# A change to a kernel

A Trainium2 kernel in raw Bass. Each change is traced through the code before it is run; then its result is given, and at the end why.

## The inputs

From the reference program:

~~~python
kernel_name = 'mk_flamingo_gated_d1_seqx_r8_4bc8f0'
~~~

The reference program's inputs, by name, type and shape:

~~~text
x: float32 [32, 64, 512]
ctx_4096: float32 [32, 64, 512]
g_xattn: float32 [1]
g_ffn: float32 [1]
L0_xattn_Wq: float32 [512, 64]
L0_xattn_Wk: float32 [512, 64]
L0_xattn_Wv: float32 [512, 64]
L0_xattn_Wo: float32 [64, 512]
L0_xattn_bo: float32 [64]
L0_xattn_g: float32 [1, 64, 1]
L0_ffn_gate_qweight: int32 [64, 1376]
L0_ffn_gate_scales: float16 [4, 1376]
L0_ffn_gate_zeros: int32 [4, 172]
L0_ffn_up_qweight: int32 [64, 1376]
L0_ffn_up_scales: float16 [4, 1376]
L0_ffn_up_zeros: int32 [4, 172]
L0_ffn_down_qweight: int32 [172, 512]
L0_ffn_down_scales: float16 [11, 512]
L0_ffn_down_zeros: int32 [11, 64]
~~~

## The kernel

This version passes the check below. Parts that the changes do not touch are left out, as marked.

~~~python
from contextlib import ExitStack
import concourse.bass as bass
from concourse import mybir
F32, F32R, BF16, F16, I32 = (mybir.dt.float32, mybir.dt.float32r, mybir.dt.bfloat16, mybir.dt.float16,
                             mybir.dt.int32)
ALU = mybir.AluOpType
ACT = mybir.ActivationFunctionType
AX = mybir.AxisListType
P = 128
BATCH, C, N = 32, 64, 512
HEADS, DH = 8, 64
O = HEADS * DH
OT = O // P
NT = N // P
PAIRS = BATCH // 2
EPS = 1e-5
INTER, GROUP, PACK = 1376, 128, 8
GH = N // GROUP
IT = (INTER + P - 1) // P
ROWS = BATCH * C
CHUNK = 512
CHUNKS = ROWS // CHUNK
TPC = CHUNK // P
UNITS = IT * CHUNKS
NJ = N // P
XSCALE = 256.0
BANKS = (0, 1, 3, 2)
ACT_BANKS = (0, 1, 3)
# ... lines 29 to 37 stand in the diff
assert IT == DOWNS * (PAIRS // 2 - 2 - GH) + 3
ZW = 16
ZROWS = GH * INTER // PACK // ZW
ZWD = 22
ZROWSD = IT * N // PACK // ZWD
def width(it):
    return min(P, INTER - it * P)
def bank_products(n, nt):
    return NJ * n + (LAST_LOWS if n == UNITS - 1 else BANKS).index(nt) + 1
# ... lines 47 to 50 left out
def moments(pool, stats, work, inv_counts, half_eps, minus_half, step, before):
# ... lines 52 to 61 left out
    tt(work[..., 4:5], stats[..., 1:2], stats[..., 4:5], ALU.subtract)
# ... lines 63 to 67 left out
def layer(nc, x, ctx, g_xattn, wq, wk, wv, wo, bo, g, matrices, g_ffn, out, xall, stats2, ident, w_gu, d_int,
          ek, ekT, xT_hi, xT_lo, scale_T):
    with ExitStack() as st:
        def sb(name, shape, dt=F32):
            return st.enter_context(nc.sbuf_tensor(name, shape, dt))
        def sem(name):
            return st.enter_context(nc.semaphore(name))
# ... lines 75 to 79 left out
        batch_sum = sb("batch_sum", [P, 32])
        minus_half = sb("minus_half", [P, 8])
        ones = sb("ones", [P, 8])
        inv_counts, half_eps = sb("inv_counts", [P, 2]), sb("half_eps", [P, 2])
        bo_col, gate_col, g_col, tanh_col, tanh_ffn = (
            sb(n, [P, 1]) for n in ("bo_col", "gate_col", "g_col", "tanh_col", "tanh_ffn"))
        ctx_raw = sb("ctx_raw", [P, 2, N])
        xn2_more = sb("xn2_more", [P, 2, N])
        xn2 = [xn2_more[:, 0, :], xn2_more[:, 1, :], ctx_raw[:, 0, :], ctx_raw[:, 1, :]]
        y0 = sb("y0", [P, N])
        ysq = sb("ysq", [P, N])
        ss_rows = sb("ss_rows", [P, P])
        ss_sq = sb("ss_sq", [P, 8])
        ss_max = sb("ss_max", [P, 8])
        rn_sq = sb("rn_sq", [P, 8])
        rn_parts = sb("rn_parts", [P, 2, 8], F32R)
        rn_rows = sb("rn_rows", [P, N], F32R)
        spread_batch = sb("spread_batch", [P, P], F32R)
        yn = sb("yn", [P, N])
        ln2_work = sb("ln2_work", [P, PAIRS, 8])
        d_scale_T = sb("d_scale_T", [P, NJ, IT])
        d_factor = sb("d_factor", [P, NJ, IT])
        d_inverse = sb("d_inverse", [P, NJ, IT])
        rescale = sb("rescale", [P, NJ, IT - 1])
        with ExitStack() as attention_only:
            def at(name, shape, dt=F32):
                return attention_only.enter_context(nc.sbuf_tensor(name, shape, dt))
            xs_hi, xs_lo = at("xs_hi", [P, 2, N], F32R), at("xs_lo", [P, 2, N], F32R)
            cs_hi, cs_lo = at("cs_hi", [P, 2, N], F32R), at("cs_lo", [P, 2, N], F32R)
            wqT_hi, wqT_lo = at("wqT_hi", [P, O], F32R), at("wqT_lo", [P, O], F32R)
            wkT_hi, wkT_lo = at("wkT_hi", [P, O], F32R), at("wkT_lo", [P, O], F32R)
            eq = at("eq", [P, 2, OT, 2, N])
            minus_spread = at("minus_spread", [P, OT, P], F32R)
            qmax = at("qmax", [P, NT, 2, C])
            qmax_rows = at("qmax_rows", [P, N], F32R)
            xn = at("xn", [P, N])
# ... lines 116 to 120 left out
            den = at("den", [P, N])
            kctxT = at("kctxT", [P, O])
            spread = at("spread", [P, OT, P], F32R)
            rden_rows = at("rden_rows", [P, N], F32R)
# ... lines 125 to 137 left out
            zero_words = at("zero_words", [P, ZWD], I32)
            zero_ints = at("zero_ints", [P, ZWD, PACK], I32)
            zero_plus = at("zero_plus", [P, ZWD * PACK], BF16)
        s_rows16 = zero[0:2 * GH + IT, 0:INTER].bitcast(F16)
        s_rows = packed[0:2 * GH + IT, :].bitcast(F32)
        acc = sb("acc", [P, 2, 2, CHUNK])
        act_gate = sb("act_gate", [P, CHUNK])
        inter = sb("inter", [P, 2, CHUNK])
# ... lines 146 to 151 stand in the diff
        small = [st.enter_context(nc.psum_tensor(f"small{i}", [P, 512], F32)) for i in range(2)]
        k_pairs = [k_pair, act_pair]
        drain_ring = [k_pair[:, 0, :], k_pair[:, 1, :], act_pair[:, 0, :], act_pair[:, 1, :]]
        wq_ps, wk_ps, wo_ps = act_pair[:, 0, :], act_pair[:, 1, :], small[0][:, :]
        f_ps = [small[0][:, :], small[1][:, :]]
        z_bank = drain_ring
        gu_bank = [dve_pair[:, 0, :], dve_pair[:, 1, :], small[0][:, :]]
        wq_in, wk_in, wvo_in, small_in = (sem(n) for n in ("wq_in", "wk_in", "wvo_in", "small_in"))
        pool_consts, dve_consts = sem("pool_consts"), sem("dve_consts")
        weights_T, wT_ready, fold_mm, fold_ready = (sem(n) for n in ("weights_T", "wT_ready", "fold_mm", "fold_ready"))
        gate_parts, spread_made = sem("gate_parts"), sem("spread_made")
        wT_hi_ready, wT_lo_ready = sem("wT_hi_ready"), sem("wT_lo_ready")
        rden_step, norm_step, ss_bounded, bn2_done, yn_ready, rn_mm = (
            sem(n) for n in ("rden_step", "norm_step", "ss_bounded", "bn2_done", "yn_ready", "rn_mm"))
        loaded = [sem("loaded_even"), sem("loaded_odd")]
        ln_stats, first_moments, pool_step, rstd_ready, xn_ready = (
            sem(n) for n in ("ln_stats", "first_moments", "pool_step", "rstd_ready", "xn_ready"))
        x_hi, x_lo, c_hi, c_lo = (sem(n) for n in ("x_hi", "x_lo", "c_hi", "c_lo"))
        t_mm, k_mm, q_mm, kt_mm, b_mm = (sem(n) for n in ("t_mm", "k_mm", "q_mm", "kt_mm", "b_mm"))
        t_max, k_max, k_exp, kt_evac, q_exp, q_norm = (
            sem(n) for n in ("t_max", "k_max", "k_exp", "kt_evac", "q_exp", "q_norm"))
        d_mm, a_mm, m_mm, qmaxT_mm, ct_mm, f_mm, ss_mm = (
            sem(n) for n in ("d_mm", "a_mm", "m_mm", "qmaxT_mm", "ct_mm", "f_mm", "ss_mm"))
        d_evac, a_evac, m_evac, qmaxT_evac, ct_evac, y_evac, ss_evac = (
            sem(n) for n in ("d_evac", "a_evac", "m_evac", "qmaxT_evac", "ct_evac", "y_evac", "ss_evac"))
        kinv_ready, rden_ready, rn_ready, x1_done = (
            sem(n) for n in ("kinv_ready", "rden_ready", "rn_ready", "x1_done"))
        den_spread, rden_gathered, ss_spread, rn_gathered = (
            sem(n) for n in ("den_spread", "rden_gathered", "ss_spread", "rn_gathered"))
        scales_in, s_cast, sT_mm, sT_ready = sem("scales_in"), sem("s_cast"), sem("sT_mm"), sem("sT_ready")
        ln2_step, ln2_late, xn2_ready, xT_mm, xT_hi_ready, xT_lo_ready = (
            sem(n) for n in ("ln2_step", "ln2_late", "xn2_ready", "xT_mm", "xT_hi_ready", "xT_lo_ready"))
        zeros_in, packed_in = sem("zeros_in"), sem("packed_in")
        nib, w_int = sem("nib"), sem("w_int")
        zwords_in, zints_ready, zplus_ready, zplus_out = (
            sem(n) for n in ("zwords_in", "zints_ready", "zplus_ready", "zplus_out"))
        tanh_ready, ident16_made = sem("tanh_ready"), sem("ident16_made")
        factor_step, rescale_ready = sem("factor_step"), sem("rescale_ready")
# ... lines 190 to 196 stand in the diff
            if kind < 2:
# ... lines 198 to 210 stand in the diff
        def last_rows(nt):
            return xall[:, PAIRS - TPC:PAIRS, nt * P:(nt + 1) * P]
        def summed(eng, n, nt):
            last = n - UNITS + 2
            if last >= 0 and nt in ((3, 2), (0, 2))[last]:
                eng.wait_ge(z_dve, UNITS - 2 + 2 * last + ((3, 2), (0, 2))[last].index(nt) + 1)
            elif last >= 0:
                eng.wait_ge(z_act, 3 * (UNITS - 2) + 2 * last + ((0, 1), (3, 1))[last].index(nt) + 1)
            elif nt == 2:
                eng.wait_ge(z_dve, n + 1)
            else:
                eng.wait_ge(z_act, 3 * n + ACT_BANKS.index(nt) + 1)
# ... lines 223 to 241 left out
        def _(sp):
            def load(p, par):
                sp.dma_start(xall[:, p, :], x_rows[p]).then_inc(loaded[par], 16)
# ... lines 245 to 254 left out
            sp.dma_start(tanh_ffn[:, :], row(g_ffn).to_broadcast([P, 1])).then_inc(small_in, 16)
# ... lines 256 to 278 left out
            def step(p, par, project, combine, residual, following=None, more=True):
# ... lines 280 to 288 left out
                if residual:
                    r2 = p - 2
                    sp.wait_ge(ss_evac, r2 + 1)
# ... lines 292 to 314 left out
            with sp.Fori(2, GH) as i:
# ... lines 316 to 319 left out
            with sp.Fori(GH + 1, PAIRS // 2 - 1) as i:
                step(2 * i, 0, True, True, True, following=(2, DOWNS * i - DOWNS * (GH + 1) + 2, 2))
                step(2 * i + 1, 1, True, True, True, following=(2, DOWNS * i - DOWNS * GH, 2))
            step(PAIRS - 2, 0, True, True, True, following=(2, IT - 1, 1), more=False)
            step(PAIRS - 1, 1, True, True, True, more=False)
            sp.wait_ge(w_int, PAIRS - 2)
            for m in range(2):
                sp.dma_start(s_rows16[m * GH:(m + 1) * GH, :], matrices[m][1]).then_inc(scales_in, 16)
            sp.dma_start(s_rows16[2 * GH:2 * GH + IT, 0:N], matrices[2][1]).then_inc(scales_in, 16)
# ... lines 329 to 337 stand in the diff
            sp.wait_ge(columns_out, 1)
            store_columns(0)
            sp.wait_ge(plain_out, 1)
            store_columns(3)
            sp.wait_ge(columns_out, 2)
            store_columns(1)
            sp.wait_ge(columns_out, 3)
            store_columns(2)
            sp.wait_ge(stored, 16 * PAIRS)
        @block.gpsimd
        def _(pool):
# ... lines 349 to 358 left out
            def inverse_norm(r):
# ... lines 360 to 364 left out
                pool.tensor_tensor(rn_parts[:, 1, :], rn_sq[:, :], rn_parts[:, 0, :].bitcast(F32),
                                   ALU.subtract).then_inc(rn_ready, 1)
                pool.wait_ge(rn_ready, 2 * r + 2)
            def ctx_low(p, par):
                pool.wait_ge(c_hi, p + 1)
                pool.tensor_tensor(cs_lo[:, par, :], ctx_raw[:, par, :], cs_hi[:, par, :].bitcast(F32),
                                   ALU.subtract).then_inc(c_lo, 1)
            def x_low(p, par):
                pool.wait_ge(x_hi, p + 1)
                pool.tensor_tensor(xs_lo[:, par, :], xn[:, :], xs_hi[:, par, :].bitcast(F32),
                                   ALU.subtract).then_inc(x_lo, 1)
            def step(p, par, residual, following=True):
# ... lines 377 to 379 left out
                elif following:
# ... lines 381 to 390 left out
            then(pool.memset(inv_counts[:, 1:2], 1.0 / N))
# ... lines 392 to 425 left out
            with pool.Fori(1, PAIRS // 2 - 1) as i:
# ... lines 427 to 443 left out
            def ffn_normalised(k):
                if k >= 4:
                    pool.wait_ge(xT_mm, k - 3)
                pool.tensor_scalar(xn2[k % 4], xall[:, k, :], ln2_work[:, k, 0:1], ln2_work[:, k, 6:7],
                                   ALU.subtract, ALU.mult).then_inc(xn2_ready, 1)
# ... lines 449 to 451 left out
            def late_residual(k):
                pool.wait_ge(yn_ready, k + 1)
                pool.tensor_tensor(xall[:, k, :], xall[:, k, :], yn[:, :], ALU.add).then_inc(x1_done, 1)
# ... lines 455 to 460 left out
                    pool.wait_ge(in_lo_ready, n - 1)
                pool.tensor_tensor(inter[0:w, n % 2, :], act_gate[0:w, :], acc[0:w, n % 2, 1, :],
                                   ALU.mult).then_inc(inter_ready, 1)
            def low_part(n):
                w = width(n % IT)
                pool.wait_ge(in_hi_ready, n + 1)
                if n >= 2:
# ... lines 468 to 473 stand in the diff
            step(PAIRS - 1, 1, True, False)
            pool.wait_ge(ct_mm, 2 * PAIRS)
            ffn_normalised(2)
            ffn_normalised(3)
            second_moments(1)
            ffn_normalised(4)
            ffn_normalised(5)
            ffn_normalised(6)
            step(PAIRS, 0, True, False)
            ffn_normalised(7)
            for n in range(UNITS):
                if n:
                    activated(n - 1)
                if n == 4:
# ... lines 488 to 493 stand in the diff
                    late_residual(PAIRS - 1)
                if n == 5:
                    late_deviation(PAIRS - 2)
                if n == 10:
                    late_deviation(PAIRS - 1)
            pool.wait_ge(inter_ready, UNITS)
            pool.wait_ge(plain_scaled_rows, 1)
            pool.tensor_tensor(last_rows(NJ - 1), last_rows(NJ - 1), act_gate[:, :].rearrange("r (t n) -> r t n", t=TPC),
# ... lines 502 to 505 left out
        def _(act):
# ... lines 507 to 509 left out
            def ctx_high(p, i, par):
                act.wait_ge(loaded[par], 32 * (i + 1))
                act.activation(cs_hi[:, par, :], ctx_raw[:, par, :], ACT.Copy).then_inc(c_hi, 1)
            def x_high(p, par):
                act.wait_ge(xn_ready, p + 1)
                act.activation(xs_hi[:, par, :], xn[:, :], ACT.Copy).then_inc(x_hi, 1)
            ctx_high(0, 0, 0)
            act.wait_ge(weights_T, 1)
            act.activation(wqT_hi[:, :], wq_ps, ACT.Copy).then_inc(wT_hi_ready, 1)
            x_high(0, 0)
            act.wait_ge(weights_T, 2)
            act.activation(wkT_hi[:, :], wk_ps, ACT.Copy, scale=-1.0).then_inc(wT_hi_ready, 1)
            act.wait_ge(weights_T, 3)
            act.activation(woT[:, :, :].rearrange("p t c -> p (t c)"), wo_ps[:, 0:OT * C], ACT.Copy).then_inc(wT_ready, 1)
            def masks():
                act.wait_ge(pool_consts, HEAD_MASKS)
                act.activation(minus_spread[:, :, :], head_of_row[:, :, :], ACT.Copy, scale=-1.0).then_inc(wT_ready, 1)
            def gates():
                act.wait_ge(pool_consts, POOL_CONSTS)
                act.activation(spread_batch[:, :], batch_of_row[:, :], ACT.Copy).then_inc(wT_ready, 1)
                act.wait_ge(small_in, 16 * 6)
                act.activation(tanh_col[:, :], tanh_col[:, :], ACT.Tanh).then_inc(gate_parts, 1)
                act.activation(tanh_ffn[:, :], tanh_ffn[:, :], ACT.Tanh).then_inc(tanh_ready, 1)
            def step(p, i, par, project, combine, residual, last=False, drain=False):
# ... lines 534 to 542 left out
                def k_transposed(t, back=0):
                    act.wait_ge(kt_mm, 4 * (p - back) + t + 1)
                    act.activation(ekT[:, t, :, :], act_pair[:, :, :], ACT.Copy).then_inc(kt_evac, 1)
# ... lines 546 to 548 left out
                def denominators():
                    act.wait_ge(d_mm, r + 1)
                    act.activation(den[:, :], small[0][:, :], ACT.Copy).then_inc(d_evac, 1)
                def outputs():
                    act.wait_ge(f_mm, r)
                    act.activation(y0[:, :], small[1][:, :], ACT.Identity, bias=bo_col[:, 0:1]).then_inc(y_evac, 1)
                    act.activation(ysq[:, :], small[1][:, :], ACT.Square, bias=bo_col[:, 0:1]).then_inc(y_evac, 1)
                def context():
                    act.wait_ge(a_mm, r + 1)
                    act.activation(kctxT[:, :], small[0][:, :], ACT.Copy).then_inc(a_evac, 1)
                def squared_norms():
                    act.wait_ge(ss_mm, r)
                    act.activation(ss_rows[:, :], small[1][:, 0:P], ACT.Copy).then_inc(ss_evac, 1)
                if drain and combine:
# ... lines 563 to 567 left out
                    act.activation(s_rows[:, 0:N], s_rows16[:, 0:N], ACT.Copy).then_inc(s_cast, 1)
                    act.activation(s_rows[0:2 * GH, N:INTER], s_rows16[0:2 * GH, N:INTER], ACT.Copy).then_inc(s_cast, 1)
# ... lines 570 to 579 left out
                    sT = drain_ring[3]
                    both = sT[:, 0:NJ * (2 * GH + IT)].rearrange("p (i c) -> p i c", c=2 * GH + IT)
                    rest = sT[:, NJ * IT:NJ * IT + 2 * GH * IT].rearrange("p (i c) -> p i c", c=2 * GH)
                    act.activation(scale_T[:, 0:NJ, :], both[:, :, 0:2 * GH], ACT.Copy, scale=1.0 / XSCALE).then_inc(sT_ready, 1)
                    act.activation(d_scale_T[:, :, :], both[:, :, 2 * GH:], ACT.Copy).then_inc(sT_ready, 1)
                    act.activation(scale_T[:, NJ:IT - 1, :], rest[:, NJ:IT - 1, :], ACT.Copy,
                                   scale=1.0 / XSCALE).then_inc(sT_ready, 1)
                    last_w = width(IT - 1)
                    act.activation(scale_T[0:last_w, IT - 1, :], rest[0:last_w, IT - 1, :], ACT.Copy,
# ... lines 589 to 593 left out
                if drain:
                    act.wait_ge(yn_ready, r - 1)
                    outputs()
                    return
                def q_maxima():
                    act.wait_ge(qmaxT_mm, p + 1)
                    act.activation(qmax_rows[:, :].rearrange("h (t e j) -> h e t j", t=NT, e=2),
                                   dve_pair[:, :, 0:NT * C].rearrange("h e (t j) -> h e t j", t=NT),
                                   ACT.Copy).then_inc(qmaxT_evac, 1)
# ... lines 603 to 648 left out
            def transposed(k):
                act.wait_ge(xT_mm, k + 1)
                act.activation(xT_hi[:, :, k * P:(k + 1) * P], xT_bank(k).rearrange("k (g r) -> k g r", g=GH),
                               ACT.Copy).then_inc(xT_hi_ready, 1)
# ... lines 653 to 656 left out
            with act.Fori(2, PAIRS // 2 - 1) as i:
# ... lines 658 to 662 left out
            def open_sum(n, m):
# ... lines 664 to 668 left out
                elif n >= 2:
                    act.wait_ge(inter_ready, n - 1)
                act.activation(acc[0:w, n % 2, m, :], gu_bank[(8 * n + m) % 3][0:w, :], ACT.Copy,
# ... lines 672 to 678 left out
            def high_part(n):
                w = width(n % IT)
                act.wait_ge(inter_ready, n + 1)
                if n >= 2:
                    act.wait_ge(z_mm, NJ * (n - 2) + 1)
                act.activation(in_hi[0:w, n % 2, :], inter[0:w, n % 2, :], ACT.Copy).then_inc(in_hi_ready, 1)
            def bank_scaled(n, nt):
                if n < 0:
                    return
                j, it = divmod(n, IT)
                act.wait_ge(z_mm, bank_products(n, nt))
                if n == 0:
                    act.wait_ge(rescale_ready, 1)
                if it < IT - 1:
# ... lines 693 to 715 stand in the diff
                    transposed(7)
                if n == 1:
                    step(PAIRS + 1, PAIRS // 2, 1, False, False, True, drain=True)
                if n == 2:
                    act.wait_ge(ss_mm, PAIRS)
                    act.activation(ss_rows[:, :], small[1][:, 0:P], ACT.Copy).then_inc(ss_evac, 1)
                bank_scaled(n - 2, 0)
# ... lines 723 to 726 left out
                if n == 2:
                    act.activation(ident16[:, :], ident[:, :], ACT.Copy).then_inc(ident16_made, 1)
                if n in NORMALISED_IN:
                    ffn_normalised(NORMALISED_IN.index(n) + 2 * TPC)
            silu(UNITS - 1)
            bank_scaled(UNITS - 2, 0)
            high_part(UNITS - 1)
            bank_scaled(UNITS - 2, 1)
            bank_scaled(UNITS - 1, 3)
# ... lines 736 to 742 stand in the diff
        def _(pe):
            pe.wait_ge(pool_consts, 2)
            for _ in range(9):
                pe.matmul(small[1][:, 0:P], ident[:, :], ident[:, :], start=True, stop=True)
            pe.wait_ge(wq_in, 32)
            for t in range(OT):
                last = pe.transpose(wq_ps[:, t * P:(t + 1) * P], wq_sb[:, t, :, :].rearrange("p a c -> p (a c)"), ident[:, :])
# ... lines 750 to 766 left out
            def scales_transposed():
                pe.wait_ge(s_cast, 2)
                for it in range(IT):
                    w = width(it)
                    rows = 2 * GH + (IT if it < NJ else 0)
                    first = it * (2 * GH + IT) if it < NJ else NJ * IT + it * 2 * GH
                    last = pe.transpose(drain_ring[3][0:w, first:first + rows], s_rows[0:rows, it * P:it * P + w],
                                        ident[0:rows, 0:rows])
                last.then_inc(sT_mm, 1)
# ... lines 776 to 789 stand in the diff
                for g in range(GH):
                    last = pe.transpose(xT_bank(k)[:, g * P:(g + 1) * P], xn2[k % 4][:, g * P:(g + 1) * P], ident[:, :])
                last.then_inc(xT_mm, 1)
            def last_output(t):
                if t == 0:
                    pe.wait_ge(m_evac, PAIRS)
                    pe.wait_ge(ss_evac, PAIRS - 1)
                pe.wait_ge(q_norm, 4 * (PAIRS - 1) + t + 1)
                for b in range(2):
                    last = pe.matmul(small[1][half(b), :], fold[:, b * OT + t, :], eq[:, (PAIRS - 1) % 2, t, b, :],
                                     start=(t == 0), stop=(t == OT - 1))
                if t == OT - 1:
                    last.then_inc(f_mm, 1)
            def last_squared_norms():
                pe.wait_ge(y_evac, 2 * PAIRS)
                for q in range(4):
                    last = pe.matmul(small[1][32 * q:32 * q + 32, 0:P], batch_sum[:, :], ysq[:, q * P:(q + 1) * P],
                                     start=True, stop=True)
                last.then_inc(ss_mm, 1)
# ... lines 809 to 815 stand in the diff
            def step(p, i, par, project, combine, residual, drain=False):
                r = p - 1
                qpar = 1 - par
                def t_logits(t, ahead=0):
                    if not project:
                        return
                    q, qp = p + ahead, (1 - par if ahead else par)
                    if t == 0:
# ... lines 824 to 826 left out
                        elif ahead:
# ... lines 828 to 836 left out
                def k_logits(t):
# ... lines 838 to 845 left out
                    elif t == 1:
# ... lines 847 to 855 left out
                def output(t):
                    if not residual:
                        return
                    if t == 0:
                        pe.wait_ge(q_norm, 4 * r)
                        pe.wait_ge(m_evac, r)
                        if at_least(p, 3):
                            pe.wait_ge(yn_ready, r - 1)
                        pe.wait_ge(ct_evac, 2 * r + 2)
                    for b in range(2):
                        last = pe.matmul(small[1][half(b), :], fold[:, k_slot(b, t), :], eq[:, par, t, b, :],
# ... lines 867 to 869 left out
                def denominators():
# ... lines 871 to 873 left out
                    if at_least(p, 3):
                        pe.wait_ge(yn_ready, r - 1)
# ... lines 876 to 879 left out
                    for tt in range(2):
                        for grp in range(4):
                            b, t = grp // 2, 2 * (grp % 2) + tt
                            last = pe.matmul(small[0][32 * grp:32 * grp + 32, :], head_sum[:, tt, :], eq[:, qpar, t, b, :],
                                             start=(tt == 0), stop=(tt == 1))
                    last.then_inc(d_mm, 1)
                def context(t):
# ... lines 887 to 890 left out
                    elif t == 0:
# ... lines 892 to 895 left out
                    for b in range(2):
                        heads = ekT[:, t, :, b * OT * DH:(b + 1) * OT * DH].rearrange("n e (t d) -> n t e d", d=DH)
                        last = pe.matmul(small[0][half(b), :].rearrange("c (t e d) -> c t e d", t=OT, e=2),
# ... lines 899 to 901 left out
                def squared_norms():
# ... lines 903 to 905 left out
                    for q in range(4):
                        if q == 3 and project:
                            pe.wait_ge(t_max, 4 * p + 4)
                        last = pe.matmul(small[1][32 * q:32 * q + 32, 0:P], batch_sum[:, :], ysq[:, q * P:(q + 1) * P],
# ... lines 910 to 922 left out
                def fold_context():
# ... lines 924 to 926 left out
                    for b in range(2):
                        for t in range(OT):
                            if b and t == OT - 1 and project:
                                pe.wait_ge(k_exp, 8 * p + 8)
                            for e in range(2):
                                last = pe.matmul(small[0][half(e), k_slot(b, t) * C:(k_slot(b, t) + 1) * C],
# ... lines 933 to 975 left out
                def k_transposed(t, back=0):
# ... lines 977 to 981 left out
                    elif not combine:
# ... lines 983 to 989 left out
                def ctx_transposed(b):
# ... lines 991 to 995 left out
                    elif b:
                        pe.wait_ge(m_evac, r + 1)
                    elif residual:
                        pe.wait_ge(ss_evac, r)
                    else:
                        pe.wait_ge(ct_evac, 2 * r + 2)
                    for t in range(NT):
                        last = pe.transpose(small[1 - b][:, t * C:(t + 1) * C], ctx_raw[half(b), par, t * P:(t + 1) * P],
                                            ident[half(b), half(b)])
                    last.then_inc(ct_mm, 1)
                def spread_inverse_norm():
# ... lines 1007 to 1012 left out
                    pe.matmul(small[0][:, :], spread_batch[0:C, :], rn_rows[0:C, :], start=True, stop=True).then_inc(rn_mm, 1)
                if drain:
                    denominators()
                    ffn_input(0)
                    ffn_input(1)
# ... lines 1018 to 1025 left out
                    ffn_input(2)
# ... lines 1027 to 1032 left out
                    ffn_input(3)
# ... lines 1034 to 1036 left out
                    ffn_input(4)
# ... lines 1038 to 1143 left out
            step(2, 1, 0, True, True, True)
            step(3, 1, 1, True, True, True)
            with pe.Fori(2, PAIRS // 2) as i:
                step(2 * i, i, 0, True, True, True)
                step(2 * i + 1, i, 1, True, True, True)
            step(PAIRS, PAIRS // 2, 0, False, True, True, drain=True)
            def gate_up(n, job):
                j, it = divmod(n, IT)
# ... lines 1152 to 1159 stand in the diff
                    if job_was < 2:
                        pe.wait_ge(s0_done, 2 * n_was + job_was + 1)
                    else:
                        pe.wait_ge(acc_done, sums_done(n_was, job_was))
                lhsT = w_gu[:, m, g, it * P:it * P + w]
                rows = slice(j * CHUNK, (j + 1) * CHUNK)
                pe.matmul(gu_bank[count % 3][0:w, :], lhsT, xT_hi[:, g, rows], start=True, stop=False)
                pe.matmul(gu_bank[count % 3][0:w, :], lhsT, xT_lo[:, g, rows], start=False, stop=True).then_inc(gu_mm, 1)
            def high_product(n, nt):
# ... lines 1169 to 1172 left out
                if n == 0 and nt == 0:
                    pe.wait_ge(xT_lo_ready, 2 * TPC)
                    pe.wait_ge(yn_ready, PAIRS - 1)
                elif n:
                    summed(pe, n - 1, nt)
                pe.matmul(z_bank[nt], d_int[0:w, it, nt * P:(nt + 1) * P], in_hi[0:w, n % 2, :], start=it == 0, stop=False,
                          skip_group_check=True)
            def low_product(n, nt):
                it = n % IT
                w = width(it)
                if nt == (LAST_LOWS[0] if n == UNITS - 1 else 0):
# ... lines 1184 to 1205 stand in the diff
                for t in range(TPC):
                    last = pe.transpose(y_columns(nt)[:, t, :], yT16[:, nt, t * P:(t + 1) * P], ident16[:, :])
                last.then_inc(yT_mm, 1)
            def rest_of_attention(it, job):
                if it == 0 and job in (1, 3, 5):
                    ffn_input(5 + job // 2)
                if it == 0 and job == 4:
# ... lines 1213 to 1220 stand in the diff
                j, it = divmod(n, IT)
                for job in range(8):
                    gate_up(n, job)
                    if n >= 2 and job < NJ:
# ... lines 1225 to 1234 stand in the diff
            high_product(UNITS - 2, 2)
            low_product(UNITS - 2, 2)
            for nt in (0, 3, 1):
                high_product(UNITS - 1, nt)
            for nt in LAST_LOWS[0:3]:
                low_product(UNITS - 1, nt)
            high_product(UNITS - 1, 2)
            low_product(UNITS - 1, 2)
            for nt in COLUMNS:
                columns_transposed(nt)
        @block.vector
        def _(dve):
            def layernorm_stats(p, i, par):
# ... lines 1248 to 1250 left out
                dve.bn_stats(stats[:, :], xall[:, p, :]).then_inc(ln_stats, 1)
            def layernorm_apply(p):
# ... lines 1253 to 1255 left out
                dve.tensor_scalar(xn[:, :], xall[:, p, :], ln_work[:, 0:1], ln_work[:, 7:8], ALU.subtract,
                                  ALU.mult).then_inc(xn_ready, 1)
            def query_weights_low():
                dve.wait_ge(wT_hi_ready, 1)
                dve.scalar_tensor_tensor(out=wqT_lo[:, :], in0=wq_ps, scalar=1.0, in1=wqT_hi[:, :].bitcast(F32),
                                         op0=ALU.mult, op1=ALU.subtract).then_inc(wT_lo_ready, 1)
# ... lines 1262 to 1283 left out
            dve.scalar_tensor_tensor(out=wkT_lo[:, :], in0=wk_ps, scalar=-1.0, in1=wkT_hi[:, :].bitcast(F32), op0=ALU.mult,
                                     op1=ALU.subtract).then_inc(wT_lo_ready, 1)
# ... lines 1286 to 1308 left out
            def less_zero(p, kind, k, count, part):
# ... lines 1310 to 1323 left out
                ins = dve.tensor_tensor(out, packed[0:rows, piece].unsqueeze(1), zero[0:rows, piece].unsqueeze(1), ALU.subtract)
# ... lines 1325 to 1329 left out
            def normed_output(r2):
                dve.wait_ge(rn_mm, r2 + 1)
                dve.wait_ge(y_evac, 2 * (r2 + 1))
                bank = rn_bank(r2) if isinstance(r2, int) else small[0][:, :]
                dve.tensor_tensor(yn[:, :], y0[:, :], bank, ALU.mult).then_inc(yn_ready, 1)
            def normed_and_gated(r2):
# ... lines 1336 to 1338 left out
                dve.scalar_tensor_tensor(out=yn[:, :], in0=rn_bank(r2), scalar=gate_col[:, 0:1], in1=y0[:, :],
                                         op0=ALU.mult, op1=ALU.mult).then_inc(yn_ready, 1)
            def gated(r2):
                dve.wait_ge(yn_ready, r2 + 1)
                dve.scalar_tensor_tensor(out=xall[:, r2, :], in0=yn[:, :], scalar=gate_col[:, 0:1],
                                         in1=xall[:, r2, :], op0=ALU.mult, op1=ALU.add).then_inc(x1_done, 1)
            def second_stats(r2):
                dve.wait_ge(x1_done, r2 + 1)
                dve.bn_stats(stats2[:, r2, :], xall[:, r2, :]).then_inc(bn2_done, 1)
# ... lines 1348 to 1357 left out
            def ffn_low(k):
                cols = slice(k * P, (k + 1) * P)
                if k == 0:
                    dve.wait_ge(a_mm, PAIRS)
                dve.wait_ge(xT_hi_ready, k + 1)
                dve.tensor_tensor(xT_lo[:, :, cols], xT_bank(k).rearrange("k (g r) -> k g r", g=GH),
                                  xT_hi[:, :, cols], ALU.subtract).then_inc(xT_lo_ready, 1)
# ... lines 1365 to 1375 left out
            def step(p, i, par, project, combine, residual, last=False, weights=None, drain=False):
                first = isinstance(p, int) and p == 0
                r, r2 = p - 1, p - 2
                def folded():
                    dve.wait_ge(m_mm, r + 1)
                    dve.wait_ge(kinv_ready, r + 1)
                    dve.tensor_tensor(fold[:, :, :], small[0][:, :].rearrange("o (s c) -> o s c", c=C),
# ... lines 1383 to 1395 left out
                def reciprocals():
# ... lines 1397 to 1403 left out
                    dve.tensor_tensor(rden_parts[:, 1, :], rden[:, :], rden_parts[:, 0, :].bitcast(F32),
                                      ALU.subtract).then_inc(rden_ready, 1)
                def context_rows(b):
                    dve.wait_ge(ct_mm, 2 * p + 2 - b)
                    dve.tensor_copy(ctxT[:, :, half(b)],
                                    small[1 - b][:, 0:NT * C].rearrange("n (t c) -> n t c", t=NT)).then_inc(ct_evac, 1)
# ... lines 1410 to 1469 left out
                if drain:
# ... lines 1471 to 1476 left out
                    ffn_low(0)
                    normalise(2)
                    bound_norms(r2)
                    ffn_low(1)
                    normalise(3)
                    ffn_low(2)
                    ffn_low(3)
                    ffn_low(4)
# ... lines 1485 to 1506 left out
            with dve.Fori(2, GH + 1) as i:
                step(2 * i, i, 0, True, True, True, weights=(0, i - 1, 1))
                step(2 * i + 1, i, 1, True, True, True, weights=(1, i - 1, 1))
            with dve.Fori(GH + 1, PAIRS // 2 - 1) as i:
# ... lines 1511 to 1533 left out
            def last_low_part():
                n, w = UNITS - 1, width(IT - 1)
                dve.wait_ge(in_hi_ready, n + 1)
                dve.wait_ge(z_mm, NJ * (n - 1))
                dve.tensor_tensor(in_lo[0:w, n % 2, :], inter[0:w, n % 2, :], in_hi[0:w, n % 2, :].bitcast(F32),
                                  ALU.subtract).then_inc(in_lo_ready, 1)
            def bank_scaled(n, nt):
                if n < 0:
                    return
                j, it = divmod(n, IT)
                dve.wait_ge(z_mm, bank_products(n, nt))
                if n == 0:
                    dve.wait_ge(rescale_ready, 1)
                if it < IT - 1:
# ... lines 1548 to 1563 stand in the diff
                if it == 0 and job in (4, 6):
                    ffn_low(3 + job // 2)
                if it == 0 and job == 7:
                    normed_and_gated(PAIRS - 2)
                if it == 1 and job == 2:
                    ffn_low(7)
                if it == 4 and job == 4:
                    second_stats(PAIRS - 2)
                    late_moments(PAIRS - 2)
                if it == 3 and job == 7:
                    bound_norms(PAIRS - 1)
                if it == 6 and job == 7:
                    late_factors(PAIRS - 2)
                if it == 6 and job == 4:
                    normed_and_gated(PAIRS - 1)
                if it == 9 and job == 4:
                    second_stats(PAIRS - 1)
# ... lines 1581 to 1595 stand in the diff
            bank_scaled(UNITS - 3, 2)
            last_activated()
            bank_scaled(UNITS - 2, 3)
            last_low_part()
            bank_scaled(UNITS - 2, 2)
            bank_scaled(UNITS - 1, 0)
            bank_scaled(UNITS - 1, 2)
            last_columns(0)
# ... lines 1604 to 1608 left out
def build(nc, x, ctx, g_xattn, g_ffn, wq, wk, wv, wo, bo, g, gate_q, gate_s, gate_z, up_q, up_s, up_z, down_q, down_s,
          down_z, out):
    with ExitStack() as st:
        xall = st.enter_context(nc.sbuf_tensor("xall", [P, PAIRS, N], F32))
# ... lines 1613 to 1615 left out
        d_int = st.enter_context(nc.sbuf_tensor("d_int", [P, IT, N], F32R))
        ek = st.enter_context(nc.sbuf_tensor("ek", [P, 2, OT, N], F32))
        ekT = st.enter_context(nc.sbuf_tensor("ekT", [P, NT, 2, O], F32))
        xT_hi, xT_lo = (t[:, :, :, :].rearrange("p a b c -> p (a b c)").bitcast(F16).rearrange("p (g r) -> p g r", g=GH)
# ... lines 1620 to 1622 left out
        layer(nc, x, ctx, g_xattn, wq, wk, wv, wo, bo, g, (gate, up, down), g_ffn, out, xall, stats2, ident, w_gu, d_int,
              ek, ekT, xT_hi, xT_lo, scale_T)
def kernel(**inputs):
# ... lines 1626 to 1634 left out
    out = nc.dram_tensor("out_x", (BATCH, C, N), F32, kind="ExternalOutput").ap()
    build(nc, *args, out)
    return run_bass_kernel_spmd(nc, [arrays], core_ids=[0]).results[0]["out_x"]
~~~

## The check

Each version is built for the chip and then run in the instruction-level simulator with its race detector on. The run must end, and the outputs must be finite and agree with the reference within bounds. A version can fail by a data race, a semaphore race, a deadlock, NaN or inf, wrong values, a read of memory that it has not written, or a refusal by the build. The simulator fills memory that was never written with NaN and refuses most reads of bytes that still belong to an earlier tile.

## Change 1, to the kernel above

~~~diff
--- before.py
+++ after.py
@@ -29,9 +29,8 @@
 LAST_LOWS = (3, 0, 1, 2)
 COLUMNS = (3, 0, 1, 2)
 NO_SCALE = 1e-20
-LATE_UNITS = (2, 4, 7, 9, 11, 18, 20, 22)
-NORMALISED_IN = (1, 3, 5, 8, 10, 13, 19, 21)
-LATE_BEFORE_ROWS = 5
+NORMALISED_IN = (1, 3, 5, 8, 10, 18, 19, 21)
+TURNED_FIRST = 13
 HEAD_MASKS, POOL_CONSTS = 13, 25
 DVE_CONSTS = 6
 DOWNS = 4
@@ -146,6 +145,8 @@
         in_hi, in_lo = sb("in_hi", [P, 2, CHUNK], F32R), sb("in_lo", [P, 2, CHUNK], F32R)
         ident16 = sb("ident16", [P, P], F16)
         yT16 = sb("yT16", [P, NJ, CHUNK], F16)
+        y16 = sb("y16", [P, TPC, N], F16)
+        x16_hi, x16_lo = sb("x16_hi", [P, 2, N], F16), sb("x16_lo", [P, 2, N], F16)
         zeros_plus = [nc.dram_tensor(f"zeros_plus{m}", shape, BF16, kind="Internal").ap()
                       for m, shape in enumerate(((GH, INTER), (GH, INTER), (IT, N)))]
         dve_pair, k_pair, act_pair = (st.enter_context(nc.psum_tensor(f"pair{i}", [P, 2, 512], F32)) for i in range(3))
@@ -190,7 +191,8 @@
         gu_mm, s0_done, acc_done, gs_ready, inter_ready, in_hi_ready, in_lo_ready = (
             sem(n) for n in ("gu_mm", "s0_done", "acc_done", "gs_ready", "inter_ready", "in_hi_ready", "in_lo_ready"))
         z_mm, z_act, z_dve, yT_mm = (sem(n) for n in ("z_mm", "z_act", "z_dve", "yT_mm"))
-        out_ready, stored = sem("out_ready"), sem("stored")
+        out_ready, stored, y_turned = sem("out_ready"), sem("stored"), sem("y_turned")
+        x16_hi_ready, x16_lo_ready, x_turned = sem("x16_hi_ready"), sem("x16_lo_ready"), sem("x_turned")
         plain_scaled_rows, plain_out, columns_out = sem("plain_scaled_rows"), sem("plain_out"), sem("columns_out")
         ln2_parts = [(0, PAIRS - 4), (PAIRS - 4, 2)]
         def unpacked_in(p, kind):
@@ -198,13 +200,11 @@
                 return 16 * (p - 1)
             return 16 * (2 * GH + 2 * (p - 1 - 2 * GH) - (1 if isinstance(p, int) and p == PAIRS - 1 else 0))
         def late_input(n):
-            return LATE_UNITS.index(n) + 2 * TPC if n in LATE_UNITS else None
+            return NORMALISED_IN.index(n - 1) + 2 * TPC if n - 1 in NORMALISED_IN else None
         def rn_bank(r2):
             return z_bank[0] if r2 == PAIRS - 2 else small[1 if r2 == PAIRS - 1 else 0][:, :]
         def xT_bank(k):
-            return drain_ring[k % 4] if k < 2 * TPC else small[1][:, :]
-        def y_rows():
-            return small[1][:, :].bitcast(F16)[:, 0:N]
+            return drain_ring[k % 4]
         def y_columns(nt):
             bank = small[1][:, :] if nt == NJ - 1 else gu_bank[nt]
             return bank.bitcast(F16)[:, 0:N].rearrange("r (t n) -> r t n", t=TPC)
@@ -329,9 +329,27 @@
             step(PAIRS, 0, False, True, True)
             step(PAIRS + 1, 1, False, False, True)
             out_rows = out.rearrange("(p two) c n -> p (two c) n", two=2)
-            with sp.Fori(0, PAIRS - TPC) as tile:
-                sp.wait_ge(out_ready, tile + 1)
-                sp.dma_start(out_rows[tile], xall[:, tile, :]).then_inc(stored, 16)
+            def input_turned(k):
+                sp.wait_ge(x16_hi_ready, k - 2 * TPC + 1)
+                sp.dma_start(xT_hi[:, :, k * P:(k + 1) * P], x16_hi[:, k % 2, :], transpose=True).then_inc(x_turned, 16)
+                sp.wait_ge(x16_lo_ready, k - 2 * TPC + 1)
+                sp.dma_start(xT_lo[:, :, k * P:(k + 1) * P], x16_lo[:, k % 2, :], transpose=True).then_inc(x_turned, 16)
+            def rows_turned(j):
+                for nt in BANKS:
+                    summed(sp, IT * j + IT - 1, nt)
+                    if j and nt == BANKS[0]:
+                        sp.wait_ge(out_ready, TPC * j)
+                    sp.dma_start(y16[:, :, nt * P:(nt + 1) * P], yT16[:, nt, :], transpose=True).then_inc(y_turned, 16)
+            for k in range(2 * TPC, TURNED_FIRST):
+                input_turned(k)
+            for j in range(CHUNKS - 1):
+                rows_turned(j)
+                for tile in range(TPC * j, TPC * (j + 1)):
+                    sp.wait_ge(out_ready, tile + 1)
+                    sp.dma_start(out_rows[tile], xall[:, tile, :]).then_inc(stored, 16)
+                if j == 0:
+                    for k in range(TURNED_FIRST, PAIRS):
+                        input_turned(k)
             def store_columns(nt):
                 sp.dma_start(out_rows[PAIRS - TPC:PAIRS, :, nt * P:(nt + 1) * P].rearrange("t r n -> r t n"),
                              last_rows(nt)).then_inc(stored, 16)
@@ -468,6 +486,12 @@
                     pool.wait_ge(z_mm, NJ * (n - 1))
                 pool.tensor_tensor(in_lo[0:w, n % 2, :], inter[0:w, n % 2, :], in_hi[0:w, n % 2, :].bitcast(F32),
                                    ALU.subtract).then_inc(in_lo_ready, 1)
+            def input_low(k):
+                pool.wait_ge(x16_hi_ready, k - 2 * TPC + 1)
+                if k >= 2 * TPC + 2:
+                    pool.wait_ge(x_turned, 32 * (k - 2 * TPC - 1))
+                pool.tensor_tensor(x16_lo[:, k % 2, :], xn2[k % 4], x16_hi[:, k % 2, :],
+                                   ALU.subtract).then_inc(x16_lo_ready, 1)
             second_moments(0)
             ffn_normalised(0)
             ffn_normalised(1)
@@ -488,6 +512,8 @@
                     step(PAIRS + 1, 1, True, False)
                 if n:
                     low_part(n - 1)
+                if late_input(n):
+                    input_low(late_input(n))
                 if n == 1:
                     late_residual(PAIRS - 2)
                 if n == 7:
@@ -693,23 +719,31 @@
                     act.activation(z_bank[nt], z_bank[nt], ACT.Copy, scale=rescale[:, nt, it:it + 1]).then_inc(z_act, 1)
                     return
                 if j:
-                    act.wait_ge(yT_mm, TPC * j)
+                    act.wait_ge(y_turned, 16 * NJ * j)
                 act.activation(yT16[:, nt, :], z_bank[nt], ACT.Copy, scale=d_factor[:, nt, it:it + 1]).then_inc(z_act, 1)
             def ffn_normalised(k):
                 if k < PAIRS - 2:
                     act.wait_ge(ln2_step, 22)
                 else:
                     act.wait_ge(ln2_late, 4 * (k - PAIRS + 2) + 4)
-                act.wait_ge(xT_mm, k - 3)
+                if k < 3 * TPC:
+                    act.wait_ge(xT_mm, k - 3)
+                else:
+                    act.wait_ge(x16_lo_ready, k - 3 * TPC + 1)
                 act.activation(xn2[k % 4], xall[:, k, :], ACT.Identity, bias=ln2_work[:, k, 5:6],
                                scale=ln2_work[:, k, 6:7]).then_inc(xn2_ready, 1)
+            def input_high(k):
+                act.wait_ge(xn2_ready, k + 1)
+                if k >= 2 * TPC + 2:
+                    act.wait_ge(x_turned, 32 * (k - 2 * TPC - 1))
+                act.activation(x16_hi[:, k % 2, :], xn2[k % 4], ACT.Copy).then_inc(x16_hi_ready, 1)
             for n in range(UNITS):
                 open_sum(n, 0)
                 open_sum(n, 1)
                 if n:
                     silu(n - 1)
-                if late_input(n - 1):
-                    transposed(late_input(n - 1))
+                if late_input(n):
+                    input_high(late_input(n))
                 if n == 0:
                     transposed(5)
                     transposed(6)
@@ -736,7 +770,7 @@
             bank_scaled(UNITS - 1, 1)
             act.wait_ge(tanh_ready, 1)
             act.wait_ge(inter_ready, UNITS)
-            act.wait_ge(yT_mm, TPC * (CHUNKS - 1) + 1)
+            act.wait_ge(yT_mm, 1)
             act.activation(act_gate[:, :].rearrange("r (t n) -> r t n", t=TPC), y_columns(NJ - 1), ACT.Copy,
                            scale=tanh_ffn[:, 0:1]).then_inc(plain_scaled_rows, 1)
         @block.tensor
@@ -776,14 +810,6 @@
             def ffn_input(k):
                 if k == 3:
                     pe.wait_ge(sT_ready, 4)
-                elif k == 2 * TPC:
-                    pe.wait_ge(ss_evac, PAIRS)
-                elif k == 2 * TPC + 2:
-                    pe.wait_ge(yn_ready, PAIRS)
-                elif k == 2 * TPC + LATE_BEFORE_ROWS:
-                    pe.wait_ge(out_ready, TPC)
-                elif k > 2 * TPC:
-                    pe.wait_ge(xT_lo_ready, k)
                 elif k >= 4:
                     pe.wait_ge(xT_lo_ready, k - 3)
                 pe.wait_ge(xn2_ready, k + 1)
@@ -809,7 +835,7 @@
             def late_inverse_norm(r2):
                 pe.wait_ge(rn_gathered, 32 * (r2 + 1))
                 if r2 == PAIRS - 1:
-                    pe.wait_ge(xT_lo_ready, 2 * TPC + 2)
+                    pe.wait_ge(ss_evac, PAIRS)
                 else:
                     pe.wait_ge(xT_lo_ready, TPC + 1)
                 pe.matmul(rn_bank(r2), spread_batch[0:C, :], rn_rows[0:C, :], start=True, stop=True).then_inc(rn_mm, 1)
@@ -1152,8 +1178,10 @@
                 w, (g, m) = width(it), divmod(job, 2)
                 if n == 0 and job == 0:
                     pe.wait_ge(w_int, PAIRS - 2)
-                if it == 0 and job == 0:
+                if it == 0 and job == 0 and j < 2:
                     pe.wait_ge(xT_lo_ready, TPC * (j + 1))
+                elif it == 0 and job == 0:
+                    pe.wait_ge(x_turned, 32 * TPC * (j - 1))
                 count = 8 * n + job
                 if count >= 3:
                     n_was, job_was = divmod(count - 3, 8)
@@ -1184,22 +1212,10 @@
                     pe.wait_ge(in_lo_ready, n + 1)
                 pe.matmul(z_bank[nt], d_int[0:w, it, nt * P:(nt + 1) * P], in_lo[0:w, n % 2, :], start=False,
                           stop=True, skip_group_check=True).then_inc(z_mm, 1)
-            def rows_transposed(j, t):
-                if t or j:
-                    pe.wait_ge(out_ready, TPC * j + t)
-                elif t == 0:
-                    pe.wait_ge(ident16_made, 1)
-                    pe.wait_ge(xT_lo_ready, 2 * TPC + LATE_BEFORE_ROWS)
-                if t == 0 and j == 1:
-                    pe.wait_ge(xT_lo_ready, PAIRS)
-                for nt in BANKS:
-                    if t == 0:
-                        summed(pe, IT * j + IT - 1, nt)
-                    last = pe.transpose(y_rows()[:, nt * P:(nt + 1) * P], yT16[:, nt, t * P:(t + 1) * P], ident16[:, :])
-                last.then_inc(yT_mm, 1)
             def columns_transposed(nt):
                 if nt == NJ - 1:
-                    pe.wait_ge(out_ready, PAIRS - TPC)
+                    pe.wait_ge(ident16_made, 1)
+                    pe.wait_ge(yn_ready, PAIRS)
                 else:
                     pe.wait_ge(acc_done, 6 * UNITS)
                 summed(pe, UNITS - 1, nt)
@@ -1213,8 +1229,6 @@
                     late_inverse_norm(PAIRS - 2)
                 if it == 2 and job == 2:
                     last_squared_norms()
-                if late_input(it) and job == 7:
-                    ffn_input(late_input(it))
                 if it == 6 and job == 1:
                     late_inverse_norm(PAIRS - 1)
             for n in range(UNITS):
@@ -1225,10 +1239,8 @@
                         high_product(n - 2, BANKS[job])
                     elif n >= 2:
                         low_product(n - 2, BANKS[job - NJ])
-                    if n <= LATE_UNITS[-1]:
+                    if n < IT:
                         rest_of_attention(n, job)
-                    if j and job == 1 and 3 <= it < 3 + TPC:
-                        rows_transposed(j - 1, it - 3)
             for product in (high_product, low_product):
                 for nt in (0, 1, 3):
                     product(UNITS - 2, nt)
@@ -1548,16 +1560,16 @@
                     dve.tensor_scalar(z_bank[nt], z_bank[nt], rescale[:, nt, it:it + 1], None, ALU.mult).then_inc(z_dve, 1)
                     return
                 if j:
-                    dve.wait_ge(yT_mm, TPC * j)
+                    dve.wait_ge(y_turned, 16 * NJ * j)
                 dve.tensor_scalar(yT16[:, nt, :], z_bank[nt], d_factor[:, nt, it:it + 1], None, ALU.mult).then_inc(z_dve, 1)
             def fed_forward(j, t):
                 tile = TPC * j + t
                 dve.wait_ge(tanh_ready, 1)
-                dve.wait_ge(yT_mm, tile + 1)
-                dve.scalar_tensor_tensor(out=xall[:, tile, :], in0=y_rows(), scalar=tanh_ffn[:, 0:1],
+                dve.wait_ge(y_turned, 16 * NJ * (j + 1))
+                dve.scalar_tensor_tensor(out=xall[:, tile, :], in0=y16[:, t, :], scalar=tanh_ffn[:, 0:1],
                                          in1=xall[:, tile, :], op0=ALU.mult, op1=ALU.add).then_inc(out_ready, 1)
             def last_columns(nt):
-                dve.wait_ge(yT_mm, TPC * (CHUNKS - 1) + COLUMNS.index(nt) + 1)
+                dve.wait_ge(yT_mm, COLUMNS.index(nt) + 1)
                 dve.scalar_tensor_tensor(out=last_rows(nt), in0=y_columns(nt), scalar=tanh_ffn[:, 0:1],
                                          in1=last_rows(nt), op0=ALU.mult, op1=ALU.add).then_inc(columns_out, 1)
             def rest_of_attention(it, job):
@@ -1581,15 +1593,13 @@
                     late_moments(PAIRS - 1)
                 if it == 12 and job == 7:
                     late_factors(PAIRS - 1)
-                if late_input(it - 1) and job == 4:
-                    ffn_low(late_input(it - 1))
             for n in range(UNITS):
                 j, it = divmod(n, IT)
                 bank_scaled(n - 3, 2)
                 for job in range(8):
                     if job >= 2:
                         add_group(n, job)
-                    if n <= LATE_UNITS[-1] + 1:
+                    if n <= 12:
                         rest_of_attention(n, job)
                     if j and job == GH and 3 <= it < 3 + TPC:
                         fed_forward(j - 1, it - 3)
~~~

### Trace

1. Hunks, in order.
- Constants: `LATE_UNITS` and `LATE_BEFORE_ROWS` go; `NORMALISED_IN = (1,3,5,8,10,18,19,21)`; `TURNED_FIRST = 13`.
- SBUF: `y16`, `x16_hi`, `x16_lo`, all F16.
- Semaphores: `y_turned`, `x16_hi_ready`, `x16_lo_ready`, `x_turned`.
- Helpers: `late_input` derives from `NORMALISED_IN`; `xT_bank` uses only `drain_ring`; `y_rows` goes.
- SP: `input_turned` and `rows_turned` issue DMA transposes; the store loop is unrolled by chunk.
- Pool: `input_low(k)` writes `x16_lo`.
- ACT: `input_high(k)` writes `x16_hi`; the `xn2` slot wait and the `yT16` reuse wait change; the final `yT_mm` wait becomes 1.
- PE: `ffn_input` for k >= 8, `rows_transposed` and their calls go; `late_inverse_norm`, `gate_up` and `columns_transposed` waits change.
- DVE: `yT16` reuse and `fed_forward` wait on `y_turned`; late `ffn_low` goes; the attention bound becomes `n <= 12`.

2. Constants. IT = ceil(1376/128) = 11, CHUNKS = 2048/512 = 4, UNITS = 44, TPC = 4, PAIRS = 16. `late_input(n)` gives n=2→8, 4→9, 6→10, 9→11, 11→12, 19→13, 20→14, 22→15. All are nonzero, so `if late_input(n)` works.

3. Space. `y16` is 4096 bytes per partition and the two x16 buffers 2048 each. They are allocated after `attention_only` closes, behind acc 8192, act_gate 2048, inter 4096, in_hi/in_lo 8192, ident16 256 and yT16 4096 = 26880. They end at 35072 from the start of that region. The attention buffers before `eq` take 24576 and `eq` 32768, so the new ones lie inside `eq[:, 0]`. Is that half still read? Pair 14 uses it, in the PE drain step. `last_output` uses `eq[:, (PAIRS - 1) % 2]`, the other half. ACT passes `wait_ge(f_mm, r)` in its drain work before n=2, and Pool and SP follow ACT through `x16_hi_ready`. No overlap remains, and the peak footprint is not raised by these.

4. Transpose operands. `x16_hi[:, k % 2, :]` is [128, 512] F16 and the destination [128, 4, 128] F16 in SBUF. `y16[:, :, nt*P:(nt+1)*P]` receives `yT16[:, nt, :]`: element [r,t,c] comes from [c, 128t+r], the same mapping as the removed PE transposes. The Trainium skill's DMA page wants HWDGE, a 2-byte dtype, SBUF destination, partitions a multiple of 16 and 32-byte alignment; slot strides are 1024 bytes and column starts multiples of 256. All are issued from SP, so there is one transposing stream. These operands satisfy the stated rules.

5. `xn2` slots. ACT writes k=8..11 after `xT_mm >= 5..8`, and PE still transposes k=0..7, so `xT_mm` reaches 8. For k=12, `x16_lo_ready >= 1` means Pool finished reading slot 0 for k=8; ACT's own read came earlier and Pool waited for its completion. At k=15 the wait is 4, for k=11. Could ACT's increment of `xn2_ready` stand in for Pool's eighth? ACT did `transposed(7)` at n=0, which needs `xT_mm >= 8`, hence all eight Pool tiles. Closed.

6. Deadlock at n=6 on ACT? `input_high(10)` waits `x_turned >= 32`. SP reaches `input_turned(8)` after `step(PAIRS + 1, ...)`, whose Pool partner runs at n=4 and whose DVE `bound_norms(PAIRS - 1)` runs at n=3. None needs ACT n=6 from the printed lines. Then k=8 hi and lo are available from n=2. For k=13, SP has first to finish chunk 0 stores, which need `fed_forward(0, t)` at DVE n=14..17; ACT produces k=13 only at n=19. ACT's k=15 wait of 192 needs k=8..13, issued by then. No cycle.

7. `y_turned`. `rows_turned(0)` gives 4 × 16 = 64. Could chunk 1's increments meet a wait for 64? SP must pass `summed(sp, 21, nt)` first; its first bank 0 comes from ACT `bank_scaled(21, 0)`, which waits `y_turned >= 64`. So all chunk 0 increments have landed before any chunk 1 transpose is issued. The same holds for 128 and 192. `y16` reuse waits `out_ready >= 4j` before the first DMA. Closed.

8. `x_turned`. SP runs k=8..12 with only these waits:
`sp.wait_ge(x16_hi_ready, k - 2 * TPC + 1)` and `sp.wait_ge(x16_lo_ready, k - 2 * TPC + 1)`.
Each k adds 16 for hi and 16 for lo on the single `x_turned`. ACT at k=10 waits `x_turned >= 32 * (10 - 9) = 32` and then overwrites `x16_hi[:, 0, :]`, the source of k=8 hi. Is k=9 kept back until that wait has passed? `x16_hi[:, 1, :]` for k=9 is written by ACT at n=4 with no `x_turned` wait, and `x16_hi_ready` becomes 2. SP may then issue k=9 hi while k=8's DMAs are in flight; k=9 lo follows when Pool runs `input_low(9)`. Up to 64 counts may be outstanding before ACT's wait for 32.

9. Can queue order rescue it? The Trainium skill's DMA page states that completion is not FIFO per issuing engine and that two in-flight DMAs sharing a semaphore can fill one another's count. Thus k=8 lo plus k=9 hi, or partial engine counts, can supply 32 while k=8 hi is still reading. The wait does not identify its increments, and the overwrite of slot 0 is then unordered too. SP never waits on `x_turned`, so no printed line orders these increments.

10. The fault repeats. k=12's slot wait is 96 while k=11 can be in flight. By contrast chunk 3's 256 is the grand total, 8 × 32, and is sound. Pool's copies of the wait, `32 * (k - 2 * TPC - 1)`, have the same weakness. Existing loads are split as `loaded_even` and `loaded_odd`, whereas this stream has two slots and one semaphore.

11. Remaining PSUM places. `small[1]` now holds squared norms, then `rn_bank(15)` after `ss_evac >= 16`, then `y_columns(3)` after `yn_ready >= 16`. `yT_mm` starts at zero for the four column transposes: 1..4 match `COLUMNS.index(nt) + 1` and ACT's wait of 1. `ident16_made` is now awaited there. PE attention calls run to n=10 and DVE to n=12, covering `it == 12`. All close.

12. Ranking: first met is ACT's `x_turned >= 32` at n=6, which k=9's increments can satisfy in place of k=8's. Values may still come out right in an orderly run, so the detector's semaphore finding is the expected failure, with the data race on `x16_hi` as its consequence. The remaining doubt is whether the simulator orders same-queue DMA completions. Forecast: semaphore race.

Verdict before the run: it fails with a semaphore race (chance of passing: 27 in 100).

### Result

The version failed with a semaphore race.

~~~text
SemaphoreRace: Activation (I-1901) waits for semaphore $202 x_turned >= 32, which can be met by SP (I-502) (incremented it to 16), SP (I-504) (incremented it to 32) and also by SP (I-506) (incremented it to 48), SP (I-508) (incremented it to 64): on hardware the wait may pass after either.
~~~

## Trying a fix

Steps 8 to 10 found it: SP I-506 and I-508 are k=9's two transposes, able to meet Activation I-1901's `x_turned >= 32` for k=8. The repair can order each pair after the previous pair's landing; one SP wait covers ACT, Pool and PE together.

~~~diff
--- before.py
+++ after.py
@@ -331,4 +331,6 @@
             out_rows = out.rearrange("(p two) c n -> p (two c) n", two=2)
             def input_turned(k):
+                if k > 2 * TPC:
+                    sp.wait_ge(x_turned, 32 * (k - 2 * TPC))
                 sp.wait_ge(x16_hi_ready, k - 2 * TPC + 1)
                 sp.dma_start(xT_hi[:, :, k * P:(k + 1) * P], x16_hi[:, k % 2, :], transpose=True).then_inc(x_turned, 16)
~~~

Every wait on `x_turned` asks for a multiple of 32. With the new wait, the increments above such a count come from DMAs issued only after all increments below it landed, so none can replace a counted one. SP waits only for DMAs it has already issued, so no cycle is added, and neither a semaphore nor a byte is. The remaining risk is a hidden fault: memory reused under the new buffers, or a wrong layout of the transposed rows. Chance of passing: 77 in 100.

The patched version passed the check.

The run confirms that with pair k issued only after `x_turned` reaches 32 * (k - 8), no wait on it can be met early; the patched version was not run on a chip. The patch cures the race but adds more order than the two slots need. It gives up the overlap of neighbouring tiles, such as the transposes of k=9 with those of k=8, and keeps the rest of the change.

## Why change 1 failed

The deciding rule is in the message and in the Trainium skill's DMA page: DMAs in flight on one semaphore can fill each other's count, and completion is not FIFO. Among DMAs in flight on one semaphore, an increment that a wait did not count is safe only when ordered after the wait or after the increments it counted.

Before the change PE transposed these tiles, with one increment of `xT_mm` each, completed in program order.

By that page a chip could be harmed: ACT could overwrite `x16_hi` while a transpose still reads it, or PE could read an unfinished `xT` tile (not run).

The trace in hindsight. The forecast of a semaphore race was right, and steps 8 and 9 decided it. One half of step 9 goes too far: if all these transposes of one shape run on the same engines, all 32 counts of k=8 lo and k=9 hi cannot land while k=8 hi is still reading, because each engine's increment lands after its earlier writes. The mixture of counts is the real case: engines that are ahead add counts for k=9 while one engine is still reading for k=8. The doubt in step 12, whether the simulator trusts same-queue completion order, is settled for these increments on one semaphore: it does not. The further slot wait of 96 in step 10 shares the cause; the patched version keeps it, and the order of issue now makes it sound. Its pass also bears out, for the simulator only, the transposes of step 4 and the `y_turned` counts of step 7. Step 3 placed the new buffers assuming that no left-out allocation shifts them, and step 6 rested partly on left-out waits.

To carry over. When PE transposes are replaced by DMAs through a two-slot buffer, check for each wait below the final total whether a later DMA, such as the other slot's, can be in flight on the same semaphore before the wait has passed and before the counted DMAs have landed; if so, give each slot its own, or issue each tile's DMAs only after the previous tile's have landed, which gives up their overlap.
